# A change to a kernel

A Trainium2 kernel in raw Bass. Each change is traced through the code before it is run; then its result is given, and at the end why.

## The inputs

From the reference program:

~~~python
kernel_name = 'mk_hybrid_d2_jaxref_r8_2f9783'
~~~

The reference program's inputs, by name, type and shape:

~~~text
L0_attn_a_x: float32 [4, 512, 128]
L0_attn_a_w_qkv: float32 [128, 384]
L0_attn_a_w_proj: float32 [128, 128]
L0_attn_a_q_gamma: float32 [8]
L0_attn_a_q_beta: float32 [8]
L0_attn_a_k_gamma: float32 [8]
L0_attn_a_k_beta: float32 [8]
L0_attn_b_W_dq: float32 [128, 32]
L0_attn_b_W_uq: float32 [32, 128]
L0_attn_b_W_dkv: float32 [128, 32]
L0_attn_b_W_uk: float32 [32, 128]
L0_attn_b_W_uv: float32 [32, 128]
L0_attn_b_W_o: float32 [128, 128]
L0_ffn_Wqkv: float32 [6, 128, 3072]
L0_ffn_q_scale: float32 [6, 64]
L0_ffn_k_scale: float32 [6, 64]
L0_ffn_Wo: float32 [6, 1024, 128]
L0_ffn_ln_g: float32 [6, 128]
L0_ffn_ln_b: float32 [6, 128]
L0_ffn_W1: float32 [6, 128, 682]
L0_ffn_b1: float32 [6, 682]
L0_ffn_W2: float32 [6, 341, 128]
L0_ffn_b2: float32 [6, 128]
L1_attn_a_w_qkv: float32 [128, 384]
L1_attn_a_proj_matrix: float32 [16, 8, 32]
L1_attn_a_w_out: float32 [128, 128]
L1_attn_a_b_out: float32 [128]
L1_attn_b_w_qkv: float32 [3, 16, 8, 128]
L1_attn_b_w_o: float32 [128, 128]
L1_ffn_w_gate: int32 [384, 128]
L1_ffn_w_up: int32 [384, 128]
L1_ffn_w_down: int32 [128, 384]
~~~

## The kernel

This version passes the check below. Parts that the changes do not touch are left out, as marked.

~~~python
import numpy as np
from contextlib import ExitStack
import concourse.bass as bass
from concourse import mybir
from concourse.alu_op_type import AluOpType as ALU
F32 = mybir.dt.float32
BF16 = mybir.dt.bfloat16
I32 = mybir.dt.int32
ACT = mybir.ActivationFunctionType
AX = mybir.AxisListType
P = 128
BATCH, SEQ = 4, 512
TOK = BATCH * SEQ
EPS = 1e-5
DEPTH, HEADS, HD, WIN = 6, 16, 64, 32
# ... lines 16 to 18 left out
FF_ROWS = [min(P, FF - P * j) for j in range(3)]
TB = SEQ // P
KEYS = 2 * WIN
NEG = -1e30
SH, SD = 16, 8
SG = SH // 4
# ... lines 25 to 27 left out
        self.sem, self.counted, self.name = sem, counted, name
        self.start = counted.get(name, 0)
    def at(self, n):
        return n + self.start
# ... lines 32 to 36 left out
def constants():
# ... lines 38 to 56 left out
    band = np.concatenate([first] + [later] * 7, 1).astype(np.float32)
# ... lines 58 to 76 left out
        self.ident = sb(ctx, "ident", [P, P])
        self.ident16 = sb(ctx, "ident16", [P, P], BF16)
        self.mean_w = sb(ctx, "mean_w", [P, P])
        self.small = sb(ctx, "small", [P, 8])
        self.ps = ctx.enter_context(nc.psum_tensor("ps", [P, 8, 512], F32))
# ... lines 82 to 93 left out
        at = [start]
# ... lines 95 to 129 left out
def load_and_transpose(core):
    nc, d = core.nc, core.d
    loaded, loaded_id, made, turned, moved = core.events("ld_x", "ld_ident", "consts_made", "x_turned", "x_moved")
    with ExitStack() as ctx:
# ... lines 134 to 136 left out
        def _(sp):
            sp.dma_start(core.ident[:, :], d["identity"]).then_inc(loaded_id.sem, 16)
# ... lines 139 to 146 left out
        def _(pe):
            pe.wait_ge(loaded_id.sem, 16)
            pe.wait_ge(loaded.sem, 16)
            for k in range(TOK // P):
                bank = k // 4 % 4
                last = pe.transpose(core.ps[:, bank, k % 4 * P:k % 4 * P + P], xt[:, k, :], core.ident[:, :])
# ... lines 153 to 155 left out
        def _(dve):
            dve.wait_ge(loaded_id.sem, 16)
            dve.tensor_copy(core.ident16[:, :], core.ident[:, :])
# ... lines 159 to 166 left out
WINDOWS = SEQ // WIN
# ... lines 168 to 170 left out
def local_block(core, attention):
    nc, d, x, z, ps = core.nc, core.d, core.x, core.z, core.ps
    ev = core.events
    pj_ready, tq_ready, tk_ready, s_ready, vp_ready, av_ready = ev(
        "pj_ready", "tq_ready", "tk_ready", "s_ready", "vp_ready", "av_ready")
    zt_ready, mean_ready, var_ready, gate_ready, value_ready, w2_ready = ev(
        "zt_ready", "mean_ready", "var_ready", "gate_ready", "value_ready", "w2_ready")
    sq_done, q_kept, ln_done, inv_done, exp_done, v_kept, band_set = ev("sq_done", "q_kept", "ln_done", "inv_done", "exp_done", "v_kept", "band_set")
    z_kept, fsq_done, fln_done, frs_done, gate_kept, gelu_done = ev("z_kept", "fsq_done", "fln_done", "frs_done", "gate_kept", "gelu_done")
    rope_done, ss_done, ssc_done, k_kept, max_done, den_done, recip_done, pturned = ev(
        "rope_done", "ss_done", "ssc_done", "k_kept", "max_done", "den_done", "recip_done", "pturned")
    tables_done, z_attn, fc_done, bias_mm, bias_done, fh_done, fm_done, z_ffn = ev(
        "tables_done", "z_attn", "fc_done", "bias_mm", "bias_done", "fh_done", "fm_done", "z_ffn")
    sum_done, qkr_done, pn_done, xs_done, fs_done, cleared = ev("sum_done", "qkr_done", "pn_done", "xs_done", "fs_done", "cleared")
    l_mean, l_centred, l_squared, l_var, l_ln, l_rstd, l_z = ev("n_mean", "n_centred", "n_squared", "n_var", "n_ln", "n_rstd", "n_done")
    ld_tables, ld_ffc, *ld_w = ev(
        "ld_tables", "ld_ffc", "ld_wq_even", "ld_wq_odd", "ld_wvo_even", "ld_wvo_odd", "ld_ff_even", "ld_ff_odd")
# ... lines 188 to 194 stand in the diff
        return m if 0 <= m < STEPS else None
    def row_of(turn):
        return slice(turn % BATCH * SEQ, turn % BATCH * SEQ + SEQ)
    def ff_turn(k, at):
        turn, s = divmod(k - at, STEPS_A_TURN)
        return turn - 1 if s == 0 and 0 <= turn - 1 < TURNS else None
    early, late = core.region(*EARLY), core.region(*LATE)
    wq0, wvo0 = early("wq", [P, 2 * INNER]), early("wvo", [P, 4, 4 * P])
# ... lines 203 to 207 left out
    bandf = early("bandf", [P, 2, TB * KEYS])
    band = early("band", [P, TB * KEYS], BF16)
    wq1, wvo1 = early("wq", [P, 2 * INNER]), early("wvo", [P, 4, 4 * P])
    rope1 = early("rope", [P, 2, TB, 2 * HD])
    wq, wvo, rope = (wq0, wq1), (wvo0, wvo1), (rope0, rope1)
    ra = late("ra", [P, 2, 2, 512])
    rb = late("rb", [P, 2, 512])
    qkr = late("qkr", [P, 2, 2, 512])
    kt = late("kt", [P, 8, WIN + SEQ])
# ... lines 217 to 221 left out
    ssq = late("ssq", [P, 2, 16])
    inv = late("inv", [P, 2, 16])
    qt = late("qt", [P, 2, 4 * TB, WIN])
    pr = late("pr", [P, 2, 8, KEYS])
    neg = late("neg", [P, 2, 8])
    den = late("den", [P, 2, 8])
    rden = late("rden", [P, 2, 8])
    pn = late("pn", [P, 2, 8, KEYS])
# ... lines 230 to 239 left out
        return next((b for b, at in LN_AT.items() if at == k - lag), None)
# ... lines 241 to 246 left out
    def sync(sp):
# ... lines 248 to 254 left out
        def load_wvo(l):
            sp.dma_start(wvo[l % 2][:, :, :], core.wvo[l].rearrange("p (j c) -> p j c", j=4)).then_inc(ld_wvo[l % 2].sem, 16)
        for k in range(-PRE, N_STEPS):
            if k == -PRE:
# ... lines 259 to 268 left out
                sp.dma_start(bandf[:, :, :], d["band"].rearrange("p (v c) -> p v c", v=2)).then_inc(ld_tables.sem, 16)
# ... lines 270 to 293 left out
    def gpsimd(pool):
# ... lines 295 to 299 left out
        for k in range(-PRE, N_STEPS):
# ... lines 301 to 308 left out
            if k == 0:
                attention.all_free(pool)
                pool.memset(kt[:, :, 0:WIN], 0.0).then_inc(cleared.sem, 1)
# ... lines 312 to 325 left out
            if m is not None:
# ... lines 327 to 330 left out
                pool.tensor_tensor(qkr[:, m % 2, :, :].rearrange("p s (h c) -> p (s h) c", c=HD),
                                   ra[:, m % 2, :, :].rearrange("p s (h c) -> p (s h) c", c=HD),
                                   inv[:, m % 2, :, None].to_broadcast([P, 16, HD]), ALU.mult).then_inc(qkr_done.sem, 1)
            turn, s = divmod(k, STEPS_A_TURN)
            if s == 2 and 2 <= turn + 1 < TURNS:
# ... lines 336 to 341 left out
                pool.wait_ge(qkr_done.sem, qkr_done.at(k - LAG_TR + 1))
# ... lines 343 to 345 left out
            if m is not None:
# ... lines 347 to 349 left out
                pool.tensor_tensor(pn[:, m % 2, :, :], pr[:, m % 2, :, :], rden[:, m % 2, :, None].to_broadcast([P, 8, KEYS]), ALU.mult).then_inc(pn_done.sem, 1)
            yield
    def tensor(pe):
# ... lines 353 to 362 left out
        def gate(a, j):
            l = a // BATCH
            at = FF + FF_AT[j]
            pe.matmul(FB[0:FF_ROWS[j], :], w1[:, l % 2, at:at + FF_ROWS[j]], fh[:, :], start=True, stop=True).then_inc(gate_ready.sem, 1)
        def value(a, j):
            l = a // BATCH
            at = FF_AT[j]
            pe.matmul(FB[0:FF_ROWS[j], :], w1[:, l % 2, at:at + FF_ROWS[j]], fh[:, :], start=True, stop=True).then_inc(value_ready.sem, 1)
        for k in range(-PRE, N_STEPS):
# ... lines 372 to 389 left out
            m = item(k, 0)
            if m is not None:
                turn, s = divmod(m, STEPS_A_TURN)
                l = turn // BATCH
                t, up = divmod(s, 2)
# ... lines 395 to 400 left out
                for qk in range(2):
                    at = qk * INNER + up * 512
                    last = pe.matmul(PJ[:, qk, :], xs[:, turn % 2, t * P:t * P + P], wq[l % 2][:, at:at + 512], start=True, stop=True)
                last.then_inc(pj_ready.sem, 1)
            if (a := ff_turn(k, 10)) is not None:
                pe.wait_ge(fm_done.sem, fm_done.at(3 * a + 2))
                value(a, 2)
            m = item(k, LAG_S)
            if m is not None:
# ... lines 410 to 429 stand in the diff
                pe.matmul(FB, core.mean_w[:, :], fq[:, :], start=True, stop=True).then_inc(var_ready.sem, 1)
            m = item(k, 0)
            if m is not None:
                values(2 * m)
# ... lines 434 to 439 stand in the diff
                t, up = divmod(s, 2)
                pe.wait_ge(pturned.sem, pturned.at(m + 1))
                pe.wait_ge(v_kept.sem, v_kept.at(turn * WINDOWS + 4 * t + 4))
                if s == 0 and turn:
                    pe.wait_ge(z_kept.sem, z_kept.at(turn))
                for i in range(2):
                    for half in (1, 0):
                        for w in range(TB):
# ... lines 448 to 450 left out
                            last = pe.matmul(PO[32 * w:32 * w + 32, t * P:t * P + P], pt[:, m % 2, i * TB + w, half, :], vs[:, v, 2 * up + i, :],
                                             start=up == 0 and i == 0 and half == 1, stop=up == 1 and i == 1 and half == 0, skip_group_check=True)
# ... lines 453 to 459 left out
            if (a := ff_turn(k, 11)) is not None:
                pe.wait_ge(fm_done.sem, fm_done.at(3 * a + 3))
                for j in range(3):
                    last = pe.matmul(FB, w2[0:FF_ROWS[j], a // BATCH % 2, j, :], fm[0:FF_ROWS[j], j, :], start=j == 0, stop=j == 2)
# ... lines 464 to 477 stand in the diff
                values(2 * m + 1)
            if (a := ff_turn(k, 3)) is not None:
                pe.wait_ge(z_kept.sem, z_kept.at(a + 1))
                if a:
# ... lines 482 to 484 left out
                for t in range(TB):
                    last = pe.transpose(FB[:, t * P:t * P + P], zt[:, t * P:t * P + P], core.ident[:, :])
                last.then_inc(zt_ready.sem, 1)
            if (a := ff_turn(k, 6)) is not None:
                if a % BATCH == 0:
# ... lines 490 to 493 left out
                    for half in range(2):
                        for j in range(3):
                            at = half * FF + FF_AT[j]
                            last = pe.matmul(FB[0:FF_ROWS[j], 3 * half + j:3 * half + j + 1], w1[:, l % 2, at:at + FF_ROWS[j]], ffc[:, 1, l:l + 1], start=True, stop=True, skip_group_check=True)
# ... lines 498 to 502 left out
    def scalar(act):
        def keep_values(n):
            turn, v = divmod(n, WINDOWS)
# ... lines 506 to 509 left out
            act.activation(vs[:, v, :, :].rearrange("p u c -> p (u c)"), VP, ACT.Copy).then_inc(v_kept.sem, 1)
        def keep_gate(a, j):
            rows = FF_ROWS[j]
# ... lines 513 to 515 left out
            act.activation(graw[0:rows, j, :], FB[0:rows, :], ACT.Identity, bias=ffb[0:rows, l % 2, 1, j:j + 1]).then_inc(gate_kept.sem, 1)
        for k in range(-PRE, N_STEPS):
# ... lines 518 to 520 left out
            if (b := ln_batch(k, 1)) is not None:
                act.wait_ge(l_var.sem, l_var.at(b + 1))
                act.activation(ln_tiles(b)[2], ln_bank(b), ACT.Ln, bias=core.small[:, EPS_COL:EPS_COL + 1]).then_inc(l_ln.sem, 1)
                act.wait_ge(l_ln.sem, l_ln.at(b + 1))
                act.activation(ln_tiles(b)[2], ln_tiles(b)[2], ACT.Exp, scale=-0.5).then_inc(l_rstd.sem, 1)
            if k == 0:
                attention.all_free(act)
            m = item(k, 0)
            if m is not None:
                act.wait_ge(pj_ready.sem, pj_ready.at(m + 1))
                if m:
                    act.wait_ge(ss_done.sem, ss_done.at(m))
                act.activation(sq[:, :, :], PJ, ACT.Square).then_inc(sq_done.sem, 1)
            if (a := ff_turn(k, 6)) is not None:
                act.wait_ge(var_ready.sem, var_ready.at(a + 1))
                act.activation(fq[:, :], FB, ACT.Ln, bias=core.small[:, EPS_COL:EPS_COL + 1]).then_inc(fln_done.sem, 1)
                act.wait_ge(fln_done.sem, fln_done.at(a + 1))
                act.activation(fq[:, :], fq[:, :], ACT.Exp, scale=-0.5).then_inc(frs_done.sem, 1)
# ... lines 539 to 544 left out
                act.preload_act_table_set("natural_log_exp_and_others")
            if m is not None:
                keep_values(2 * m)
            if (a := ff_turn(k, 3)) is not None:
                act.wait_ge(av_ready.sem, av_ready.at((a + 1) * STEPS_A_TURN))
# ... lines 550 to 572 stand in the diff
                if m >= 2:
                    act.wait_ge(qkr_done.sem, qkr_done.at(m - 1))
                act.activation(inv[:, m % 2, :], ssq[:, m % 2, :], ACT.Ln, scale=NORM_SCALE).then_inc(ln_done.sem, 1)
                keep_values(2 * m + 1)
            if (a := ff_turn(k, 8)) is not None:
# ... lines 578 to 583 left out
            if m is not None:
                act.wait_ge(ln_done.sem, ln_done.at(m + 1))
                act.activation(inv[:, m % 2, :], inv[:, m % 2, :], ACT.Exp, scale=-0.5, bias=core.small[:, LN_UP_COL:LN_UP_COL + 1]).then_inc(inv_done.sem, 1)
# ... lines 587 to 589 left out
    def vector(dve):
        def tables(l):
            for kind in range(2):
                dve.tensor_tensor(rope[l % 2][:, kind, :, :], base[:, kind, :, :],
                                  scales[:, l, kind, :, :, :].rearrange("p s e c -> p (s e c)")[:, None, :].to_broadcast([P, TB, 2 * HD]), ALU.mult).then_inc(tables_done.sem, 1)
        def product(a, j):
            rows, l = FF_ROWS[j], a // BATCH
            dve.wait_ge(value_ready.sem, value_ready.at(3 * a + j + 1))
            dve.wait_ge(gelu_done.sem, gelu_done.at(a + 1))
            dve.scalar_tensor_tensor(fm[0:rows, j, :], FB[0:rows, :], ffb[0:rows, l % 2, 0, j:j + 1], gl[0:rows, j, :], ALU.add, ALU.mult).then_inc(fm_done.sem, 1)
        for k in range(-PRE, N_STEPS):
# ... lines 601 to 610 left out
            if k == -6:
                dve.wait_ge(ld_tables.sem, ld_tables.at(16 * 11))
                dve.tensor_copy(band[:, :], bandf[:, 0, :]).then_inc(tables_done.sem, 1)
                tables(0)
            if k == 0:
                attention.all_free(dve)
# ... lines 617 to 623 stand in the diff
                if m >= 2:
                    dve.wait_ge(pn_done.sem, pn_done.at(m - 1))
                dve.reciprocal(rden[:, m % 2, :], den[:, m % 2, :]).then_inc(recip_done.sem, 1)
            m = item(k, 0)
            if m is not None:
                turn, s = divmod(m, STEPS_A_TURN)
# ... lines 630 to 635 left out
                if m >= 2:
                    dve.wait_ge(qkr_done.sem, qkr_done.at(m - 1))
                both = PJ.rearrange("p s (h c) -> p s h c", c=HD)
                table = rope[l % 2][:, 0, t, :].rearrange("p (s c) -> p s c", s=2)[:, :, None, :].to_broadcast([P, 2, 8, HD])
                dve.tensor_tensor(ra[:, m % 2, :, :].rearrange("p s (h c) -> p s h c", c=HD), both, table, ALU.mult)
                halves = PJ.rearrange("p s (h e c) -> p s h e c", h=8, e=2)[:, :, :, ::-1, :]
                tableh = rope[l % 2][:, 1, t, :].rearrange("p (s e c) -> p s e c", s=2, e=2)[:, :, None, :, :].to_broadcast([P, 2, 8, 2, HD // 2])
                dve.tensor_tensor(rb[:, :, :].rearrange("p s (h e c) -> p s h e c", h=8, e=2), halves, tableh, ALU.mult).then_inc(rope_done.sem, 1)
            if (a := ff_turn(k, 5)) is not None:
                dve.wait_ge(mean_ready.sem, mean_ready.at(a + 1))
                dve.tensor_tensor(fc[:, :], fs[:, :], FB, ALU.subtract).then_inc(fc_done.sem, 1)
            if (a := ff_turn(k, 6)) is not None:
# ... lines 648 to 652 left out
                if a % BATCH == 0:
                    dve.wait_ge(bias_mm.sem, bias_mm.at(l + 1))
                    sums = FB[:, 0:6].rearrange("p (s j) -> p s j", s=2)
# ... lines 656 to 658 left out
            if (a := ff_turn(k, 11)) is not None:
                l = a // BATCH
                dve.wait_ge(w2_ready.sem, w2_ready.at(a + 1))
                dve.scalar_tensor_tensor(z[:, row_of(a)], FB, ffc[:, 2, l:l + 1], z[:, row_of(a)], ALU.add, ALU.add).then_inc(z_ffn.sem, 1)
            if m is not None:
                if m >= 2:
                    dve.wait_ge(ln_done.sem, ln_done.at(m - 1))
                dve.tensor_reduce(ssq[:, m % 2, :], sq[:, :, :].rearrange("p s (h c) -> p (s h) c", c=HD), AX.X, ALU.add).then_inc(ss_done.sem, 1)
# ... lines 667 to 684 stand in the diff
                dve.tensor_reduce(den[:, m % 2, :], pr[:, m % 2, :, :], AX.X, ALU.add).then_inc(den_done.sem, 1)
            m = item(k, LAG_PN)
            if m is not None:
                dve.wait_ge(pn_done.sem, pn_done.at(m + 1))
# ... lines 689 to 693 left out
            turn, s = divmod(k, STEPS_A_TURN)
# ... lines 695 to 697 left out
    for e in (pj_ready, tq_ready, tk_ready, s_ready, av_ready, sq_done, q_kept, ln_done, inv_done, exp_done,
              rope_done, ss_done, ssc_done, k_kept, max_done, den_done, recip_done, pturned, sum_done, qkr_done, pn_done):
# ... lines 700 to 702 left out
    band_set.leave(STEPS - 1)
# ... lines 704 to 720 left out
    def early_free(eng):
        eng.wait_ge(vp_ready.sem, vp_ready.at(TURNS * WINDOWS))
        eng.wait_ge(rope_done.sem, rope_done.at(STEPS))
        eng.wait_ge(ss_done.sem, ss_done.at(STEPS))
        eng.wait_ge(band_set.sem, band_set.at(STEPS - 1))
# ... lines 726 to 740 left out
def load_output_weights(core, sp, wp, w, sem):
    rows = w.rearrange("(g j c) m -> j g c m", g=SG, j=4)
    for j in range(4):
        sp.dma_start(wp[32 * j:32 * j + 32, :], rows[j]).then_inc(sem, 16)
# ... lines 745 to 750 left out
def small_attention(core, kind, local=None, linear=None, source=None):
    nc, d, x, z, ps = core.nc, core.d, core.x, core.z, core.ps
# ... lines 753 to 780 left out
    squared, row_ln, row_rstd, latent_kept, q_kept, k_kept, qk_squared, qk_ln, qk_rstd = ev(
        "n_squared", "n_ln", "n_rstd", "sa_latent_kept", "sa_q_kept", "sa_k_kept", "sa_qk_squared", "sa_qk_ln", "sa_qk_rstd")
    exp_done, out_kept = ev("sa_exp_done", "sa_out_kept")
    x_summed, centred, row_done, v_kept, max_done, max_kept, mcut_done, out_normed, added = ev(
# ... lines 785 to 787 left out
    vw_mm, vw_kept_act, vw_kept_dve = ev("vw_mm", "vw_kept_act", "vw_kept_dve")
# ... lines 789 to 791 left out
    SLOT = PARTS * SD
    STACK_AT = (7, 9, 11)
    pieces = nc.dram_tensor(f"{kind}_pieces", (BATCH, PARTS, 2, P, SEQ), BF16, kind="Internal").ap()
    if kind == "norm":
        core.wvo = nc.dram_tensor("wvo_scratch", (DEPTH, P, 4 * 4 * P), F32, kind="Internal").ap()
# ... lines 797 to 837 left out
    ou = (heads_only if kind == "plain" else side)("ou", [P, 2, SEQ])
    qs, ks = (qs0, qs1), (ks0, ks1)
    on = out[:, 0, :]
    turned, compact = (out[:, 1 + i, :].rearrange("p (t c) -> p t c", c=32) for i in range(2))
    if kind == "norm":
# ... lines 843 to 848 stand in the diff
    else:
        tmp = cut[:, :, :, :].rearrange("p a b c -> p (a b c)").bitcast(F32).rearrange("p (s c) -> p s c", c=P)
    mean = pt[:, 1, 0:2 * SH].rearrange("p (s h) -> p s h", s=2)
    by_channel = lambda a: a.rearrange("p s (c h) -> p s h c", c=SD)
    by_head = lambda a: a.rearrange("p s (h c) -> p s h c", c=SD)
    n_ld = {"norm": 2 + 4 + 4, "latent": 6 + 4, "plain": 3}[kind]
    if kind == "norm":
        with nc.Block() as block:
# ... lines 857 to 862 left out
            def _(sp):
                sp.dma_start(mean8[:, :], d["mean_of_8"]).then_inc(ld_w.sem, 16)
                sp.dma_start(tmp[:, 0:3, :], d[f"{n}_w_qkv"].rearrange("p (s c) -> p s c", s=3)).then_inc(ld_w.sem, 16)
                for col, name in enumerate(("q_gamma", "q_beta", "k_gamma", "k_beta")):
                    by_row = d[f"{n}_{name}"][:, None].to_broadcast([SD, SH])
                    sp.dma_start(gb[:, col:col + 1], by_row, allow_slow_non_contiguous=True).then_inc(ld_w.sem, 16)
                load_output_weights(core, sp, wp, d[f"{n}_w_proj"], ld_w.sem)
                for l in range(DEPTH):
                    sp.dma_start(wv[l], d["L0_ffn_Wqkv"][l, :, 2 * INNER:3 * INNER]).then_inc(ld_vw[l].sem, 16)
                    sp.dma_start(wo[l], d["L0_ffn_Wo"][l].rearrange("(k p) c -> p k c", p=P)).then_inc(ld_vw[l].sem, 16)
            @block.vector
            def _(dve):
                dve.wait_ge(ld_w.sem, ld_w.at(16 * n_ld))
                heads = tmp[:, 0:2, :].rearrange("p s (h c) -> p s h c", c=SD)
                dve.tensor_reduce(mean[:, :, :], heads, AX.X, ALU.add).then_inc(prep_dve.sem, 1)
# ... lines 878 to 880 left out
                dve.tensor_tensor(by_channel(w[:, 0:2, :]), by_head(tmp[:, 0:2, :]),
                                  mean[:, :, :, None].to_broadcast([P, 2, SH, SD]), ALU.subtract).then_inc(prep_dve.sem, 1)
                dve.tensor_copy(w[:, 2, :], tmp[:, 2, :])
                dve.tensor_scalar(gb[:, 0:2], gb[:, 0:2], scale, None, ALU.mult).then_inc(prep_dve.sem, 1)
    def sync(sp):
# ... lines 886 to 888 left out
        def stack(b, s, p, heads, done):
            rows = (qs, ks)[s][b % 2][SLOT * p:SLOT * p + SLOT, heads, :]
            if s == 0:
                of_part = pieces[b, p, 0].rearrange("(c h) t -> c h t", c=SD)[:, heads, :].rearrange("c h t -> c (h t)")
                sp.dma_start(rows, of_part[:, None, :].to_broadcast([SD, PARTS, rows.shape[1] * SEQ])).then_inc(done.sem, 16)
            else:
                all_parts = pieces[b, :, 1].rearrange("e (c h) t -> c e h t", c=SD)[:, :, heads, :].rearrange("c e h t -> c e (h t)")
                sp.dma_start(rows, all_parts).then_inc(done.sem, 16)
# ... lines 897 to 945 left out
    def gpsimd(pool):
        def cut_step(b, step):
            if step == 0:
                if kind == "norm":
                    pool.wait_ge(qk_ready.sem, qk_ready.at(b + 1))
                else:
                    pool.wait_ge(q_kept.sem, q_kept.at(b + 1))
                    pool.wait_ge(k_kept.sem, k_kept.at(b + 1))
# ... lines 954 to 962 left out
        def set_ones(par):
            rows = ks[par][:, :, :].rearrange("r h t -> r (h t)").bitcast(F32)
            pool.memset(rows, TWO_ONES).then_inc(ones_set.sem, 1)
# ... lines 966 to 1016 left out
    def tensor(pe):
# ... lines 1018 to 1025 left out
        def prepare(k):
            if (b := batch_at(k, -10)) is not None:
# ... lines 1028 to 1039 left out
                elif b:
                    pe.wait_ge(k_kept.sem, k_kept.at(b))
# ... lines 1042 to 1054 left out
            else:
# ... lines 1056 to 1058 left out
                if (b := batch_at(k, -6)) is not None:
                    pe.wait_ge(q_kept.sem, q_kept.at(b + 1))
                    pe.matmul(ROW, w[:, 1, :], hb[:, b % 2, :], start=True, stop=True).then_inc(k_mm.sem, 1)
            if (b := batch_at(k, 11)) is not None and b >= 2:
                if kind == "latent" and b + 1 < BATCH:
                    pe.wait_ge(q_kept.sem, q_kept.at(b + 2))
                elif b + 1 < BATCH:
                    pe.wait_ge(k_kept.sem, k_kept.at(b + 2))
                elif kind == "norm":
                    pe.wait_ge(qk_ln.sem, qk_ln.at(2 * b + 2))
                else:
                    pe.wait_ge(k_kept.sem, k_kept.at(b + 1))
                values(b)
            if kind == "latent" and (b := batch_at(k, -3)) is not None:
                pe.wait_ge(q_kept.sem, q_kept.at(b + 1))
# ... lines 1074 to 1085 left out
            if (b := batch_at(k, 0)) is not None and b < 2:
                if kind == "norm":
                    pe.wait_ge(qk_ln.sem, qk_ln.at(2 * b + 2))
                else:
                    pe.wait_ge(k_kept.sem, k_kept.at(b + 1))
                values(b)
        def scores(k, n_):
# ... lines 1093 to 1100 left out
            if i_ >= 3:
                pe.wait_ge(max_done.sem, max_done.at(i_ - 2))
# ... lines 1103 to 1127 left out
        for k in range(FIRST, LAST):
# ... lines 1129 to 1134 left out
            if kind == "plain" and k == FIRST + 5:
                pe.wait_ge(prep_dve.sem, prep_dve.at(3))
                pe.transpose(ROW[:, 0:P], tmp[:, 4, :], core.ident[:, :]).then_inc(prep_pe.sem, 1)
            hs, ht = head_at(k, 0), head_at(k, LAG)
            for n_ in range(NP):
                if hs is not None:
                    scores(hs, n_)
                if n_ == 1 and k % 4 == 0 and 0 <= k // 4 - 1 < ROW_GROUPS:
# ... lines 1143 to 1145 left out
                    pe.wait_ge(max_done.sem, max_done.at(4 * NP * (g + 1)))
                    if (before := group_at(k, 13)) is not None and before % SG == SG - 1:
                        pe.wait_ge(added.sem, added.at(before // SG + 1))
                    pe.matmul(ps[0:4 * TB, MISC_BANK, 0:P], nm[:, g % 2, :, :].rearrange("p h i -> p (h i)"), core.ident[:, :], start=True, stop=True).then_inc(mt_mm.sem, 1)
                if ht is not None:
                    turned_scores(ht, n_)
            for at, blocks in AV_AT.items():
                if (g := group_at(k, 4 + at)) is not None:
# ... lines 1154 to 1160 left out
                    for j in blocks:
                        off, cols = part[j]
                        for hh in range(4):
                            last = pe.matmul(ps[32 * hh:32 * hh + 32, AV_BANK, SEQ - cols:SEQ], va[:, g // SG % 2, j, 4 * (g % SG) + hh, :],
                                             pt[:, (4 * g + hh) % RING, off:off + cols], start=j == 0, stop=j == TB - 1, skip_group_check=True)
# ... lines 1166 to 1174 left out
            if (l := layer_at(k, TURN_VW)) is not None:
                pe.wait_ge(ld_vw[l].sem, ld_vw[l].at(32))
                if l:
                    pe.wait_ge(vw_kept_act.sem, vw_kept_act.at(2 * l - 1))
                    pe.wait_ge(vw_kept_dve.sem, vw_kept_dve.at(2 * l - 1))
                for c in range(8):
                    last = pe.transpose(ps[:, c // 4, c % 4 * P:c % 4 * P + P], wv[l][:, c * P:c * P + P], core.ident[:, :])
                last.then_inc(vw_mm.sem, 1)
            if (l := layer_at(k, MAKE_VW)) is not None:
                pe.wait_ge(vw_kept_act.sem, vw_kept_act.at(2 * l + 1))
                pe.wait_ge(vw_kept_dve.sem, vw_kept_dve.at(2 * l + 1))
                if l:
                    pe.wait_ge(vw_kept_act.sem, vw_kept_act.at(2 * l))
# ... lines 1188 to 1196 stand in the diff
        ROW = ps[:, ROW_BANK, :]
        def keep_values(b):
            act.wait_ge(v_mm.sem, v_mm.at(b + 1))
            if b == 0:
# ... lines 1201 to 1203 left out
            act.activation(va[:, b % 2, :, :, 0:SD], ROW.rearrange("p (t h c) -> p t h c", t=TB, h=SH), ACT.Copy).then_inc(v_kept.sem, 1)
        def keep_maxima(g):
# ... lines 1206 to 1208 left out
            act.activation(mf[:, :], ps[0:4 * TB, MISC_BANK, 0:P], ACT.Copy).then_inc(max_kept.sem, 1)
        def prepare(k):
# ... lines 1211 to 1215 left out
            if (b := batch_at(k, -9)) is not None:
                act.wait_ge(var_mm.sem, var_mm.at(b + 1))
                act.activation(xq[:, 1, :], ROW, ACT.Ln, bias=core.small[:, EPS_COL:EPS_COL + 1]).then_inc(row_ln.sem, 1)
                act.wait_ge(row_ln.sem, row_ln.at(b + 1))
                act.activation(xq[:, 1, :], xq[:, 1, :], ACT.Exp, scale=-0.5).then_inc(row_rstd.sem, 1)
            if kind == "norm":
                if (b := batch_at(k, -7)) is not None:
                    act.wait_ge(q_mm.sem, q_mm.at(b + 1))
                    act.activation(xq[:, 0, :], ROW, ACT.Copy).then_inc(q_kept.sem, 1)
                if (b := batch_at(k, -6)) is not None:
                    act.wait_ge(k_mm.sem, k_mm.at(b + 1))
                    act.activation(xq[:, 1, :], ROW, ACT.Copy).then_inc(k_kept.sem, 1)
                if (b := batch_at(k, -5)) is not None:
                    act.wait_ge(k_kept.sem, k_kept.at(b + 1))
                    act.activation(x1[:, :, :], xq[:, :, :], ACT.Square).then_inc(qk_squared.sem, 1)
                if (b := batch_at(k, -4)) is not None:
                    act.wait_ge(qvar_mm.sem, qvar_mm.at(b + 1))
                    act.activation(xf[:, 0, :], ROW, ACT.Ln, bias=core.small[:, EPS_COL:EPS_COL + 1]).then_inc(qk_ln.sem, 1)
                if (b := batch_at(k, -3)) is not None:
                    act.wait_ge(kvar_mm.sem, kvar_mm.at(b + 1))
                    act.activation(xf[:, 1, :], ROW, ACT.Ln, bias=core.small[:, EPS_COL:EPS_COL + 1]).then_inc(qk_ln.sem, 1)
                    act.wait_ge(qk_ln.sem, qk_ln.at(2 * b + 2))
                    act.activation(xf[:, :, :], xf[:, :, :], ACT.Exp, scale=-0.5).then_inc(qk_rstd.sem, 1)
# ... lines 1239 to 1245 left out
            if kind != "norm":
                if (b := batch_at(k, -5 if kind == "latent" else -7)) is not None:
                    act.wait_ge(q_mm.sem, q_mm.at(b + 1))
                    act.activation(xf[:, 0, :], ROW, ACT.Copy, scale=scale).then_inc(q_kept.sem, 1)
                if (b := batch_at(k, -3 if kind == "latent" else -6)) is not None:
                    act.wait_ge(k_mm.sem, k_mm.at(b + 1))
                    act.activation(xf[:, 1, :], ROW, ACT.Copy).then_inc(k_kept.sem, 1)
        for k in range(FIRST, LAST):
# ... lines 1254 to 1260 left out
            if (g := group_at(k, 8)) is not None:
# ... lines 1262 to 1264 left out
                act.activation(ou[:, g % 2, :], ps[:, AV_BANK, :], ACT.Copy).then_inc(out_kept.sem, 1)
            if (h := head_at(k, LAG)) is not None:
# ... lines 1267 to 1271 left out
                for n_, piece in enumerate(k_pieces):
# ... lines 1273 to 1276 left out
                    act.activation(pt[:, h % RING, col:col + cols], ps[:, K_BANKS[i_ % 2], 0:cols], ACT.Exp).then_inc(exp_done.sem, 1)
# ... lines 1278 to 1285 left out
                keep_values(b)
            if (l := layer_at(k, TURN_VW)) is not None:
                act.wait_ge(vw_mm.sem, vw_mm.at(2 * l + 1))
                act.activation(wvt[l % 2][:, 0:4, :], ps[:, 0, :].rearrange("p (k c) -> p k c", c=P), ACT.Copy).then_inc(vw_kept_act.sem, 1)
            if (l := layer_at(k, MAKE_VW)) is not None:
# ... lines 1291 to 1297 stand in the diff
            yield
    def vector(dve):
        ROW = ps[:, ROW_BANK, :]
        for k in range(FIRST, LAST):
            if kind == "latent" and k == FIRST + 3:
# ... lines 1303 to 1321 left out
            if (h := head_at(k, 0)) is not None:
# ... lines 1323 to 1325 left out
                for n_, piece in enumerate(q_pieces):
                    i_ = NP * h + n_
                    dve.wait_ge(s_mm.sem, s_mm.at(i_ + 1))
                    for i, col in piece:
                        keys = P * (i + 1) if causal else SEQ
                        last = dve.tensor_reduce(nm[:, g % 2, h % 4, i:i + 1], ps[:, Q_BANKS[i_ % 3], col:col + keys], AX.X, ALU.max, negate=True)
                    last.then_inc(max_done.sem, 1)
            if (g := group_at(k, 9)) is not None:
# ... lines 1334 to 1340 left out
                dve.tensor_tensor(compact[:, :, SD * (g % SG):SD * (g % SG) + SD], turned[:, :, 0:SD],
                                  rd[:, :, None].to_broadcast([P, SEQ // 32, SD]), ALU.mult).then_inc(out_normed.sem, 1)
# ... lines 1343 to 1361 left out
            if (l := layer_at(k, TURN_VW)) is not None:
                dve.wait_ge(vw_mm.sem, vw_mm.at(2 * l + 1))
                if l >= 2:
                    dve.wait_ge(vw_mm.sem, vw_mm.at(2 * l - 2))
                dve.tensor_copy(wvt[l % 2][:, 4:8, :], ps[:, 1, :].rearrange("p (k c) -> p k c", c=P)).then_inc(vw_kept_dve.sem, 1)
            if (l := layer_at(k, MAKE_VW)) is not None:
# ... lines 1368 to 1374 stand in the diff
    if kind == "norm":
        for e in (qvar_mm, kvar_mm, qk_squared, qk_rstd, qk_normed, qk_ready):
            e.leave(BATCH)
        qk_ln.leave(2 * BATCH)
# ... lines 1379 to 1383 left out
    for e in (s_mm, st_mm, max_done, exp_done):
# ... lines 1385 to 1407 left out
    def row_free(eng):
# ... lines 1409 to 1411 left out
        else:
            eng.wait_ge(k_kept.sem, k_kept.at(BATCH))
# ... lines 1414 to 1421 left out
def linear_attention(core, local):
    nc, d, x, z, ps = core.nc, core.d, core.x, core.z, core.ps
# ... lines 1424 to 1453 left out
    on = out[:, 0, :]
# ... lines 1455 to 1550 left out
    def scalar(act):
        for k in range(LIN_FIRST, LAST):
# ... lines 1553 to 1555 left out
            if (b := batch_at(k, -3)) is not None:
                act.wait_ge(norm_mm.sem, norm_mm.at(2 * b + 2))
                act.activation(rs[:, :], ps[:, VAR_BANK, :], ACT.Ln, bias=core.small[:, EPS_COL:EPS_COL + 1]).then_inc(norm_act.sem, 1)
                act.wait_ge(norm_act.sem, norm_act.at(3 * b + 2))
                act.activation(rs[:, :], rs[:, :], ACT.Exp, scale=-0.5).then_inc(norm_act.sem, 1)
            if (b := batch_at(k, 0)) is not None:
                act.wait_ge(proj_mm.sem, proj_mm.at(b + 1))
                act.activation(qk[:, :, :], ps[:, 0:2, :], ACT.Copy).then_inc(qk_kept.sem, 1)
            b, g = part_at(k, 9, SG)
            if b is not None:
# ... lines 1566 to 1568 left out
                act.activation(ou[:, g % 2, :], ps[:, g % 2, :], ACT.Identity, bias=cols[:, 1:2]).then_inc(out_kept.sem, 1)
# ... lines 1570 to 1577 left out
    def vector(dve):
        for k in range(LIN_FIRST, LAST):
# ... lines 1580 to 1584 left out
            if k == -3:
                dve.wait_ge(ld_w.sem, ld_w.at(96))
                dve.tensor_tensor(feat_w[:, :, :], pm[:, None, :].to_broadcast([P, SH, 32]),
                                  hoc[:, :, None].to_broadcast([P, SH, 32]), ALU.mult).then_inc(prep_dve.sem, 1)
# ... lines 1589 to 1599 left out
            if (b := batch_at(k, 8)) is not None:
                dve.wait_ge(kv_mm.sem, kv_mm.at(b + 1))
                dve.tensor_tensor(kv[:, :, :], ps[:, KV_BANK, :].rearrange("p (g c) -> p g c", g=SG),
                                  own[:, None, :].to_broadcast([P, SG, P]), ALU.mult).then_inc(kv_kept.sem, 1)
# ... lines 1604 to 1608 left out
            if b is not None:
# ... lines 1610 to 1617 left out
                dve.tensor_tensor(compact[:, :, SD * i:SD * i + SD], turned[:, :, 0:SD],
                                  rd[:, :, None].to_broadcast([P, SEQ // 32, SD]), ALU.mult).then_inc(out_normed.sem, 1)
# ... lines 1620 to 1648 left out
def swiglu(core, source, local=None):
    nc, d, x, z, ps = core.nc, core.d, core.x, core.z, core.ps
# ... lines 1651 to 1662 left out
        core.sw = tile("sw", [P, 3, T, P]), tile("sg", [P, T, SEQ]), tile("se", [P, T, SEQ]), tile("sx", [P, SEQ])
# ... lines 1664 to 1745 left out
    def scalar(act):
        for k in range(FIRST, LAST):
# ... lines 1748 to 1750 left out
            if (b := batch_at(k, 1)) is not None:
                act.wait_ge(norm_mm.sem, norm_mm.at(2 * b + 2))
                act.activation(se[:, 1, :], row_bank(b), ACT.Ln, bias=core.small[:, EPS_COL:EPS_COL + 1]).then_inc(norm_act.sem, 1)
                act.wait_ge(norm_act.sem, norm_act.at(3 * b + 2))
                act.activation(se[:, 1, :], se[:, 1, :], ACT.Exp, scale=-0.5).then_inc(norm_act.sem, 1)
                if apart(b):
                    act.preload_act_table(ACT.Silu)
            for j in range(T):
                if (b := batch_at(k, GATE_AT[j])) is not None:
                    act.wait_ge(gate_mm.sem, gate_mm.at(T * b + j + 1))
                    act.activation(sg[:, j, :], gate_bank(b, j), ACT.Silu if apart(b) else ACT.Copy).then_inc(gate_kept.sem, 1)
            if (b := batch_at(k, GATE_AT[-1] + 1)) is not None and not apart(b):
                act.wait_ge(gate_kept.sem, gate_kept.at(T * b + T))
                act.activation(se[:, :, :], sg[:, :, :], ACT.Exp, scale=-1.0).then_inc(silu_done.sem, 1)
                act.wait_ge(silu_done.sem, silu_done.at(T * b + 1))
                act.activation(se[:, :, :], se[:, :, :], ACT.Ln, bias=core.small[:, ONE_COL:ONE_COL + 1]).then_inc(silu_done.sem, 1)
                act.wait_ge(silu_done.sem, silu_done.at(T * b + 2))
                act.activation(se[:, :, :], se[:, :, :], ACT.Exp, scale=-1.0).then_inc(silu_done.sem, 1)
            if not first and (b := batch_at(k, TURN_AT)) is not None:
                act.wait_ge(x_turned.sem, x_turned.at(b + 1))
                act.activation(z[:, cols_of(b)], row_bank(b), ACT.Copy).then_inc(x_moved.sem, 1)
# ... lines 1772 to 1838 left out
        core = Core(nc, ctx, d)
# ... lines 1840 to 1867 left out
~~~

## The check

Each version is built for the chip and then run in the instruction-level simulator with its race detector on. The run must end, and the outputs must be finite and agree with the reference within bounds. A version can fail by a data race, a semaphore race, a deadlock, NaN or inf, wrong values, a read of memory that it has not written, or a refusal by the build. The simulator fills memory that was never written with NaN and refuses most reads of bytes that still belong to an earlier tile.

## Change 1, to the kernel above

~~~diff
--- before.py
+++ after.py
@@ -188,7 +188,7 @@
     ld_wq, ld_wvo, ld_ff = ld_w[0:2], ld_w[2:4], ld_w[4:6]
     LAG_TR, LAG_S, LAG_PN, LAG_AV = 1, 2, 3, 4
     N_STEPS = STEPS + 12
-    PJ, TQ, TK, SB, VP, PO, FB = ps[:, 0:2, :], ps[:, 2, :], ps[:, 3, :], ps[:, 4, :], ps[:, 5, :], ps[:, 6, :], ps[:, 7, :]
+    PJ, TURN, SB, VP, PO, FB = ps[:, 0:2, :], ps[:, 2, :], ps[:, 3:5, 0:TB * KEYS], ps[:, 5, :], ps[:, 6, :], ps[:, 7, :]
     FF_LOADS_A_LAYER = 3
     def item(k, lag):
         m = k - lag
@@ -410,20 +410,18 @@
                 t, up = divmod(m % STEPS_A_TURN, 2)
                 if m == 0:
                     pe.wait_ge(tables_done.sem, tables_done.at(1))
-                    pe.matmul(SB.rearrange("p (i c) -> p i c", i=2), core.ident16[:, :], band[:, None, :].to_broadcast([P, 2, TB * KEYS]),
-                              start=True, stop=False, skip_group_check=True)
+                    for e in range(2):
+                        pe.matmul(SB[:, e, :], core.ident16[:, :], band[:, :], start=True, stop=False, skip_group_check=True)
                 else:
                     pe.wait_ge(band_set.sem, band_set.at(m))
                 pe.wait_ge(q_kept.sem, q_kept.at(m + 1))
                 pe.wait_ge(k_kept.sem, k_kept.at(m + 1))
-                for i in range(2):
-                    for w in range(TB):
-                        for j in range(4):
-                            p, e = divmod(j, 2)
+                for w in range(TB):
+                    for pair in range(4):
+                        for e in range(2):
                             rows = slice(64 * e, 64 * e + 64)
-                            at = (i * TB + w) * KEYS
-                            last = pe.matmul(SB[32 * j:32 * j + 32, at:at + KEYS], qt[rows, m % 2, (2 * i + p) * TB + w, :],
-                                             kt[rows, 4 * up + 2 * i + p, t * P + w * WIN:t * P + w * WIN + KEYS], start=False, stop=i == 1 and w == TB - 1, skip_group_check=True)
+                            last = pe.matmul(SB[32 * pair:32 * pair + 32, e, w * KEYS:w * KEYS + KEYS], qt[rows, m % 2, pair * TB + w, :],
+                                             kt[rows, 4 * up + pair, t * P + w * WIN:t * P + w * WIN + KEYS], start=False, stop=w == TB - 1, skip_group_check=True)
                 last.then_inc(s_ready.sem, 1)
             if (a := ff_turn(k, 6)) is not None:
                 pe.wait_ge(fsq_done.sem, fsq_done.at(a + 1))
@@ -434,6 +432,13 @@
             if (a := ff_turn(k, 5)) is not None:
                 pe.wait_ge(fs_done.sem, fs_done.at(a + 1))
                 pe.matmul(FB, core.mean_w[:, :], fs[:, :], start=True, stop=True).then_inc(mean_ready.sem, 1)
+            m = item(k, LAG_TR)
+            if m is not None:
+                pe.wait_ge(qkr_done.sem, qkr_done.at(m + 1))
+                pe.wait_ge(k_kept.sem, k_kept.at(m))
+                for j in range(4):
+                    last = pe.transpose(TURN[:, j * P:j * P + P], qkr[:, m % 2, 0, j * P:j * P + P], core.ident[:, :])
+                last.then_inc(tq_ready.sem, 1)
             m = item(k, LAG_AV)
             if m is not None:
                 turn, s = divmod(m, STEPS_A_TURN)
@@ -464,14 +469,9 @@
                 last.then_inc(w2_ready.sem, 1)
             m = item(k, LAG_TR)
             if m is not None:
-                pe.wait_ge(qkr_done.sem, qkr_done.at(m + 1))
-                pe.wait_ge(q_kept.sem, q_kept.at(m))
+                pe.wait_ge(q_kept.sem, q_kept.at(m + 1))
                 for j in range(4):
-                    last = pe.transpose(TQ[:, j * P:j * P + P], qkr[:, m % 2, 0, j * P:j * P + P], core.ident[:, :])
-                last.then_inc(tq_ready.sem, 1)
-                pe.wait_ge(k_kept.sem, k_kept.at(m))
-                for j in range(4):
-                    last = pe.transpose(TK[:, j * P:j * P + P], qkr[:, m % 2, 1, j * P:j * P + P], core.ident[:, :])
+                    last = pe.transpose(TURN[:, j * P:j * P + P], qkr[:, m % 2, 1, j * P:j * P + P], core.ident[:, :])
                 last.then_inc(tk_ready.sem, 1)
             m = item(k, 0)
             if m is not None:
@@ -550,23 +550,23 @@
                 if a:
                     act.wait_ge(zt_ready.sem, zt_ready.at(a))
                 act.activation(zt[:, :], PO, ACT.Copy).then_inc(z_kept.sem, 1)
+            m = item(k, LAG_TR)
+            if m is not None:
+                act.wait_ge(tq_ready.sem, tq_ready.at(m + 1))
+                act.activation(qt[:, m % 2, :, :].rearrange("p w c -> p (w c)"), TURN, ACT.Copy).then_inc(q_kept.sem, 1)
             m = item(k, LAG_S)
             if m is not None:
                 act.wait_ge(max_done.sem, max_done.at(m + 1))
                 if m >= 2:
                     act.wait_ge(pn_done.sem, pn_done.at(m - 1))
                 for n in range(8):
-                    last = act.activation(pr[:, m % 2, n, :], SB[:, n * KEYS:n * KEYS + KEYS], ACT.Exp, bias=neg[:, m % 2, n:n + 1])
+                    last = act.activation(pr[:, m % 2, n, :], SB[:, n // TB, n % TB * KEYS:n % TB * KEYS + KEYS], ACT.Exp, bias=neg[:, m % 2, n:n + 1])
                 last.then_inc(exp_done.sem, 1)
             before = m
-            m = item(k, LAG_TR)
-            if m is not None:
-                act.wait_ge(tq_ready.sem, tq_ready.at(m + 1))
-                act.activation(qt[:, m % 2, :, :].rearrange("p w c -> p (w c)"), TQ, ACT.Copy).then_inc(q_kept.sem, 1)
             if before is not None and before + 1 < STEPS:
                 kind = 0 if (before + 1) % STEPS_A_TURN < 2 else 1
                 act.wait_ge(exp_done.sem, exp_done.at(before + 1))
-                act.activation(SB.rearrange("p (i c) -> p i c", i=2), bandf[:, kind, None, :].to_broadcast([P, 2, TB * KEYS]), ACT.Copy).then_inc(band_set.sem, 1)
+                act.activation(SB, bandf[:, kind, None, :].to_broadcast([P, 2, TB * KEYS]), ACT.Copy).then_inc(band_set.sem, 1)
             m = item(k, 0)
             if m is not None:
                 act.wait_ge(ssc_done.sem, ssc_done.at(m + 1))
@@ -617,7 +617,7 @@
             m = item(k, LAG_S)
             if m is not None:
                 dve.wait_ge(s_ready.sem, s_ready.at(m + 1))
-                dve.tensor_reduce(neg[:, m % 2, :], SB.rearrange("p (n c) -> p n c", c=KEYS), AX.X, ALU.max, negate=True).then_inc(max_done.sem, 1)
+                dve.tensor_reduce(neg[:, m % 2, :].rearrange("p (e w) -> p e w", e=2), SB.rearrange("p e (w c) -> p e w c", c=KEYS), AX.X, ALU.max, negate=True).then_inc(max_done.sem, 1)
             m = item(k, LAG_PN)
             if m is not None:
                 dve.wait_ge(den_done.sem, den_done.at(m + 1))
@@ -667,18 +667,18 @@
             if (a := ff_turn(k, 9)) is not None:
                 product(a, 0)
                 product(a, 1)
+            m = item(k, 0)
+            if m is not None:
+                dve.wait_ge(ss_done.sem, ss_done.at(m + 1))
+                dve.tensor_scalar(ssq[:, m % 2, :], ssq[:, m % 2, :], 1e-24, None, ALU.max).then_inc(ssc_done.sem, 1)
             m = item(k, LAG_TR)
             if m is not None:
                 dve.wait_ge(tk_ready.sem, tk_ready.at(m + 1))
                 t, up = divmod(m % STEPS_A_TURN, 2)
-                dve.tensor_copy(kt[:, 4 * up:4 * up + 4, WIN + t * P:WIN + t * P + P], TK.rearrange("p (k c) -> p k c", k=4)).then_inc(k_kept.sem, 1)
+                dve.tensor_copy(kt[:, 4 * up:4 * up + 4, WIN + t * P:WIN + t * P + P], TURN.rearrange("p (k c) -> p k c", k=4)).then_inc(k_kept.sem, 1)
             if (a := ff_turn(k, 3)) is not None:
                 dve.wait_ge(zt_ready.sem, zt_ready.at(a + 1))
                 dve.tensor_tensor(z[:, row_of(a)], z[:, row_of(a)], FB, ALU.add).then_inc(z_attn.sem, 1)
-            m = item(k, 0)
-            if m is not None:
-                dve.wait_ge(ss_done.sem, ss_done.at(m + 1))
-                dve.tensor_scalar(ssq[:, m % 2, :], ssq[:, m % 2, :], 1e-24, None, ALU.max).then_inc(ssc_done.sem, 1)
             m = item(k, LAG_S)
             if m is not None:
                 dve.wait_ge(exp_done.sem, exp_done.at(m + 1))
@@ -843,6 +843,7 @@
         wv = [pt[:, 2 + l, 0:INNER] for l in range(DEPTH)]
         wo = [pt[:, 2 + l, INNER:2 * INNER].rearrange("p (k c) -> p k c", c=P) for l in range(DEPTH)]
         wvo = [pt[:, i, :].rearrange("p (j c) -> p j c", j=4) for i in range(2)]
+        by_unit = lambda a: a.rearrange("p j (u c) -> p u j c", u=4)
         wvt = [out[:, 2 * i:2 * i + 2, :].rearrange("p g (k c) -> p (g k) c", c=P) for i in range(2)]
     if kind == "norm":
         tmp = pt[:, 0, 0:4 * P].rearrange("p (s c) -> p s c", s=4)
@@ -1188,9 +1189,9 @@
                     pe.wait_ge(vw_kept_dve.sem, vw_kept_dve.at(2 * l))
                 for c in range(8):
                     for e in range(2):
-                        u, j = divmod(2 * c + e, 4)
+                        u, j = 2 * (c // 4) + e, c % 4
                         rows = slice(64 * e, 64 * e + 64)
-                        last = pe.matmul(ps[:, 2 + j, u * P:u * P + P], wvt[l % 2][rows, c, :], wo[l][rows, c, :], start=True, stop=True)
+                        last = pe.matmul(ps[:, 2 + u, j * P:j * P + P], wvt[l % 2][rows, c, :], wo[l][rows, c, :], start=True, stop=True)
                 last.then_inc(vw_mm.sem, 1)
             yield
     def scalar(act):
@@ -1291,7 +1292,7 @@
                 act.wait_ge(vw_mm.sem, vw_mm.at(2 * l + 2))
                 if l >= 2:
                     act.wait_ge(vw_stored[l % 2].sem, vw_stored[l % 2].at(16 * (l // 2)))
-                act.activation(wvo[l % 2][:, 0:2, :], ps[:, 2:4, :], ACT.Copy).then_inc(vw_kept_act.sem, 1)
+                act.activation(by_unit(wvo[l % 2])[:, 0:2, :, :], ps[:, 2:4, :].rearrange("p u (j c) -> p u j c", j=4), ACT.Copy).then_inc(vw_kept_act.sem, 1)
                 act.wait_ge(vw_kept_act.sem, vw_kept_act.at(2 * l + 2))
                 act.wait_ge(vw_kept_dve.sem, vw_kept_dve.at(2 * l + 2))
                 act.dma_start(core.wvo[l], pt[:, l % 2, :]).then_inc(vw_stored[l % 2].sem, 16)
@@ -1368,7 +1369,7 @@
                 dve.wait_ge(vw_mm.sem, vw_mm.at(2 * l + 2))
                 if l >= 2:
                     dve.wait_ge(vw_stored[l % 2].sem, vw_stored[l % 2].at(16 * (l // 2)))
-                dve.tensor_copy(wvo[l % 2][:, 2:4, :], ps[:, 4:6, :]).then_inc(vw_kept_dve.sem, 1)
+                dve.tensor_copy(by_unit(wvo[l % 2])[:, 2:4, :, :], ps[:, 4:6, :].rearrange("p u (j c) -> p u j c", j=4)).then_inc(vw_kept_dve.sem, 1)
             yield
     for e in (mean_mm, var_mm, q_mm, k_mm, v_mm, y_mm, squared, row_ln, row_rstd, q_kept, k_kept, centred, row_done, v_kept, added):
         e.leave(BATCH)
~~~

### Trace

1. Hunks in order.
   - Bank names: TQ (2), TK (3), SB (4) become TURN (2) and SB = `ps[:, 3:5, 0:TB * KEYS]`, that is 256 columns in each of banks 3 and 4.
   - PE scores: band seed per bank, loop order w/pair/e, bank e, partitions 32*pair.
   - PE: Q transposes move before the AV block, into TURN.
   - PE: K transposes stay, into TURN, now waiting `q_kept.at(m + 1)`.
   - ACT: the Q copy moves before exp; exp and band reset use the two-bank SB.
   - DVE: max reduce over `[P,2,4,64]`.
   - DVE: the ssq clamp moves before the K copy; the K copy reads TURN.
   - Norm attention: `by_unit`; weight-product matmuls to `ps[:, 2 + u, j * P:...]`; ACT and DVE copies permuted.

2. TURN reuse. Can Q of step m overwrite K of m-1 while DVE reads it? PE does `pe.wait_ge(k_kept.sem, k_kept.at(m))` first; with m=0 the value is the start, with m=5 it needs five copies, the fifth being K of m=4. Can K overwrite Q while ACT reads it? `q_kept.at(m + 1)` is met only after ACT's copy of Q m. ACT waits `tq_ready.at(m + 1)` and DVE `tk_ready.at(m + 1)`. Every pair of accesses to bank 2 is ordered.

3. Deadlock: the new edge is PE K transposes ← ACT Q copy, both in step k. ACT reaches that copy after `pj_ready`, `ss_done.at(m)` of the previous step, FF work, `keep_values(2 * m)` and perhaps `av_ready.at((a + 1) * STEPS_A_TURN)`. Projections and `values(2 * m)` precede on PE. For the AV wait, taking eight steps a turn (t of 0..3, up of 0..1), ff_turn(k,3) gives k = 8(a+1)+3, where LAG_AV gives m = 8(a+1)-1; that AV is issued in step k before the K transposes. So ACT proceeds, z_kept and q_kept follow, and PE goes on.

4. The bias path: DVE waits `bias_mm.at(l + 1)` at ff_turn(k,6), and PE issues it after the K transposes. Does ACT's Q copy need something from DVE later than that wait? It needs `tq_ready`, hence `qkr_done` of k-1, whose visible inputs (`inv`, `ra`) are made on ACT and DVE in step k-1, and `k_kept` of k-2, from DVE step k-1. The max reduce and rope come before the bias wait. `var_ready`, for ACT's earlier FF work, comes from PE before the AV block. No cycle in the printed lines; lines 539 to 544 on ACT and 312 to 330 on Pool are left out.

5. ACT now waits `tq_ready` before exp. The Q transposes come after the scores of k-2 on PE, and wait on nothing that exp of this step makes. DVE's wait on `exp_done` for den comes after its K copy, and that copy needs only tk_ready, whose chain was run above. At the drain, k = STEPS+1: LAG_TR is None, scores and exp still run, and `before + 1 < STEPS` is false. It ends.

6. The moved clamp: `ssc_done` follows its own `ss_done` wait, with ss_reduce earlier in the step. ACT consumes `ssc_done.at(m + 1)` after the band reset. Moving it earlier removes a delay and leaves its wait in place. `m` is reassigned before every block that uses it: LAG_TR, then LAG_S, with `before = m` on ACT still LAG_S.

7. Seeding. At m=0 two matmuls with start=True write 128 partitions by 256 columns, one in bank 3, one in bank 4. The Trainium skill (PSUM) says the first clears a whole bank's bits on the quadrants written and sets those of the columns written; distinct banks cannot disturb each other. All 256 score columns (w*64, w = 0..3) then have bits set. Later resets come from ACT, which does not alter bits, so start=False adds to the band. Scores wait `band_set.at(m)`, the reset waits `exp_done`, and exp waits `max_done`: ordered.

8. Row tiles. K=64 rows at 0 and 64 are different row tiles; e=0 writes only bank 3 and e=1 only bank 4. That meets the Trainium skill's PSUM rule that different row tiles must not access one bank at the same time. The weight products have u = 2*(c//4)+e: e=0 uses banks 2 and 4, e=1 banks 3 and 5, also apart.

9. Head numbering. Old: n = i*4+w, partition group j, head 8up+4i+j. New: n = e*4+w, group pair, head 8up+2*pair+e. AV pairs n's first part with unit 2*up+i, so unit 2up+e, slot j must hold head 8up+2j+e. The product for head 2c+e goes to u = 2*(c//4)+e, j = c%4: c=5, e=1 is head 11, u=3, j=1, and 8*1+2*1+1 = 11. Head 0 gives u=0, j=0; head 15 (c=7, e=1) gives u=3, j=3. The values agree, as does `kt[rows, 4 * up + pair]`.

10. Copies. `by_unit` of `[P,4,512]` gives `[P,4,4,128]`; ACT takes u 0..1 from banks 2 and 3, DVE u 2..3 from banks 4 and 5. Each element reaches wvo column u*128 of row j, the old layout, so the store and reload need no change. The interleaved bytes are disjoint, and the DMA waits for both engines. Bank reuse still waits both `vw_kept` counts at 2*l.

11. Shapes. neg `[P,2,4]` receives the reduction of `[P,2,4,64]`; exp uses bank n//4, column n%4*64, with neg column n: consistent. The band reset is `[P,2,256]` from a broadcast, in fp32, written to PSUM by ACT: legal.

12. qt and kt slots. ACT overwrites qt[(k-1)%2] after tq_ready, which follows the scores of k-2 on PE; the skill states that MATMULs complete in program order, so the readers from k-3 are done. DVE's kt write after tk_ready has the same cover.

13. Bank 3 now lives until exp of the last step rather than the last K copy. Releases to the following stage other than `early_free` (in lines 726 to 740) and `ln_bank` are left out, so they settle nothing. Bank 3's first local use moves from k=1 to k=2, later than before.

14. Weighing: the riskiest new access is the shared TURN bank, closed by `q_kept.at(m + 1)` and `k_kept.at(m)`. Nothing printed fails; the remaining risk is the unseen release of bank 3, which would be a race. A pass is forecast.

Verdict before the run: it passes the check (chance of passing: 80 in 100).

### Result

The version passed the check. It also gave the right result on a Trainium2 chip.

## Why change 1 passed

A near version failed with a data race:

~~~text
PsumBankConflict: PSUM bank conflict (core 0): PE WRITE(ps) and the earlier PE WRITE(ps) both use PSUM bank 2, partitions 0-31, and nothing orders them: the earlier instruction is PE instruction #27 and engine PE is only synchronized with PE instructions through #26. PSUM collision: two Tensor Engine matmuls from different row tiles (stationary operands at SBUF partitions 0 and 64, tiling mode 64x128) write the same PSUM bank quadrant (partitions 0-127 and 0-127) without ordering. The PE array runs different row tiles of one tiling mode concurrently; on trn2 this is NRT error 1004 (PSUM_COLLISION) at 4 or more fp32 columns per matmul and silently wrong sums at 1-2 columns.
[cut]
~~~

From that version to this one:

~~~diff
--- before.py
+++ after.py
@@ -844,4 +844,5 @@
         wo = [pt[:, 2 + l, INNER:2 * INNER].rearrange("p (k c) -> p k c", c=P) for l in range(DEPTH)]
         wvo = [pt[:, i, :].rearrange("p (j c) -> p j c", j=4) for i in range(2)]
+        by_unit = lambda a: a.rearrange("p j (u c) -> p u j c", u=4)
         wvt = [out[:, 2 * i:2 * i + 2, :].rearrange("p g (k c) -> p (g k) c", c=P) for i in range(2)]
     if kind == "norm":
@@ -1191,5 +1192,5 @@
                         u, j = 2 * (c // 4) + e, c % 4
                         rows = slice(64 * e, 64 * e + 64)
-                        last = pe.matmul(ps[:, 2 + j, u * P:u * P + P], wvt[l % 2][rows, c, :], wo[l][rows, c, :], start=True, stop=True)
+                        last = pe.matmul(ps[:, 2 + u, j * P:j * P + P], wvt[l % 2][rows, c, :], wo[l][rows, c, :], start=True, stop=True)
                 last.then_inc(vw_mm.sem, 1)
             yield
@@ -1292,5 +1293,5 @@
                 if l >= 2:
                     act.wait_ge(vw_stored[l % 2].sem, vw_stored[l % 2].at(16 * (l // 2)))
-                act.activation(wvo[l % 2][:, 0:2, :], ps[:, 2:4, :], ACT.Copy).then_inc(vw_kept_act.sem, 1)
+                act.activation(by_unit(wvo[l % 2])[:, 0:2, :, :], ps[:, 2:4, :].rearrange("p u (j c) -> p u j c", j=4), ACT.Copy).then_inc(vw_kept_act.sem, 1)
                 act.wait_ge(vw_kept_act.sem, vw_kept_act.at(2 * l + 2))
                 act.wait_ge(vw_kept_dve.sem, vw_kept_dve.at(2 * l + 2))
@@ -1369,5 +1370,5 @@
                 if l >= 2:
                     dve.wait_ge(vw_stored[l % 2].sem, vw_stored[l % 2].at(16 * (l // 2)))
-                dve.tensor_copy(wvo[l % 2][:, 2:4, :], ps[:, 4:6, :]).then_inc(vw_kept_dve.sem, 1)
+                dve.tensor_copy(by_unit(wvo[l % 2])[:, 2:4, :, :], ps[:, 4:6, :].rearrange("p u (j c) -> p u j c", j=4)).then_inc(vw_kept_dve.sem, 1)
             yield
     for e in (mean_mm, var_mm, q_mm, k_mm, v_mm, y_mm, squared, row_ln, row_rstd, q_kept, k_kept, centred, row_done, v_kept, added):
~~~

The place that could most easily have broken is the weight product in the norm stage. For one `c`, the two matmuls `wvt[l % 2][rows, c, :]` with `rows = slice(64 * e, 64 * e + 64)` have stationary operands at partitions 0 and 64, so they run on different row tiles, and nothing waits between them.

The near version already had `u, j = 2 * (c // 4) + e, c % 4` but wrote `ps[:, 2 + j, u * P:u * P + P]`. There `j` does not depend on `e`, so for c=0 both matmuls hit bank 2, at columns 0 and 128. The message names exactly that: bank 2, stationary partitions 0 and 64, two PE writes unordered.

The passing line writes `ps[:, 2 + u, j * P:j * P + P]`: e=0 uses banks 2 and 4, e=1 banks 3 and 5. The rule is in the message and in the Trainium skill's PSUM page: matmuls from different row tiles of one tiling mode may not write the same quadrant of one bank at the same time. Disjoint columns do not help.

The two `by_unit` copies restore the old layout of `wvo` from the transposed bank order. The scores obey the same rule: `SB[32 * pair:32 * pair + 32, e, ...]` gives each row tile its own bank.

In the kernel before the change, `divmod(2 * c + e, 4)` put e=0 and e=1 in banks of different parity.

The trace in hindsight. The forecast was right. Step 8 decided it: it names both pairs of row tiles and gives the right banks, 2 and 4 against 3 and 5. Steps 9 and 10 recount correctly: head 11 lands at u=3, j=1, head 15 at u=3, j=3, and `by_unit` gives `[P,4,4,128]`. Step 2's waits close the sharing of TURN.



Step 4 leaned on left-out lines of ACT and Pool, and step 13 on the left-out releases and `ln_bank`. The pass settles for the simulator that no deadlock or race arises there; the chip run gave the right result. Step 3's eight steps a turn was assumed, since the constant is not printed, though `divmod(s, 2)` with t of 0..3 supports it.

To carry over. When a change reassigns the PSUM banks of matmuls that contract over 64 partitions, check that the bank index, or the output's quadrant, depends on the row half, so that unordered matmuls from partitions 0 and 64 never share a quadrant of one bank; then check that the evacuating copies follow the new order.
